# A change to a kernel

A Trainium2 kernel in raw Bass. Each change is traced through the code before it is run; then its result is given, and at the end why.

## The inputs

From the reference program:

~~~python
kernel_name = 'mk_seq_postln_d1_jaxref_r4_98ecc4'
~~~

The reference program's inputs, by name, type and shape:

~~~text
L0_attn_hidden: float32 [8, 512, 512]
L0_attn_time_decay: float32 [512]
L0_attn_time_first: float32 [512]
L0_attn_time_mix_key: float32 [1, 1, 512]
L0_attn_time_mix_value: float32 [1, 1, 512]
L0_attn_time_mix_receptance: float32 [1, 1, 512]
L0_attn_Wk: float32 [512, 512]
L0_attn_Wv: float32 [512, 512]
L0_attn_Wr: float32 [512, 512]
L0_attn_Wo: float32 [512, 512]
L0_ffn_router_w: float32 [8, 512]
L0_ffn_down_w: float32 [8, 16, 512]
L0_ffn_up_w: float32 [8, 512, 16]
~~~

## The kernel

This version passes the check below. Parts that the changes do not touch are left out, as marked.

~~~python
from contextlib import ExitStack
import concourse.bass as bass
from concourse import mybir
F32 = mybir.dt.float32
F32R = mybir.dt.float32r
ALU = mybir.AluOpType
ACT = mybir.ActivationFunctionType
AX = mybir.AxisListType
NB, T, H = 8, 512, 512
C = H // 128
NT = T // 128
E, I = 8, 16
EI = E * I
HD = EI + E
# ... lines 15 to 20 stand in the diff
        def sb(name, shape, dt=F32):
            return ctx.enter_context(nc.sbuf_tensor(name, shape, dt))
        def bank(name, n=1):
            return ctx.enter_context(nc.psum_tensor(name, [128, 512 * n], F32))
        def sem(name):
# ... lines 26 to 53 stand in the diff
        HS = sb("HS", [128, NT, HD])
        AGT = sb("AGT", [128, T])
        GS = sb("GS", [128, 3, NT * E])
        GM = sb("GM", [128, 3, NT])
        LN = [[sb(f"ST{i}", [128, NT, 6]), sb(f"MV{i}", [128, NT, 2]), sb(f"LV{i}", [128, NT]),
               sb(f"RS{i}", [128, NT]), sb(f"NM{i}", [128, NT])] for i in range(2)]
        PK, PR = bank("PK"), bank("PR")
        PV = [bank("PV0"), bank("PV1")]
        PY = bank("PY", 2)
        PX = [bank("PX0"), bank("PX1")]
        TD, TF, NTD, CC, NCC = (CST[:, i, :] for i in range(5))
# ... lines 65 to 73 stand in the diff
        SLOTS = range(U + 11)
        def unit(u):
            return 0 <= u < U
        def batch(b):
# ... lines 78 to 163 stand in the diff
                    eng.wait_ge(q["rw"], C * (b + 1))
                    eng.wait_ge(q["hc"], b)
                    if b == 0:
                        eng.wait_ge(q["wo"], 16)
                if n >= 2:
# ... lines 169 to 175 stand in the diff
                b, n = divmod(t, NT)
                if t == 0:
                    eng.wait_ge(q["idn"], 1)
                if n == 0:
                    eng.wait_ge(q["res2"], NT * b)
                if n >= 2:
                    eng.wait_ge(q["x1t"], t - 1)
                eng.wait_ge(q["nrm"], t + 1)
                for c in range(C):
                    last = eng.transpose(PX[t % 2][:, 128 * c:128 * c + 128],
                                         XN[b % 2][:, n, 128 * c:128 * c + 128], IDN[:, :])
                last.then_inc(q["tr"], 1)
            def hidden(t):
                b, n = divmod(t, NT)
                if t == 0:
                    eng.wait_ge(q["dr"], 16)
                if n == 0:
                    eng.wait_ge(q["res"], NT * (b + 1))
                eng.wait_ge(q["x1t"], t + 1)
                o = 512 * (n // 2) + HD * (n % 2)
                for c in range(C):
                    last = eng.matmul(PY[:, o:o + HD], X1T[:, c, 128 * n:128 * n + 128], DR[:, c, :],
                                      start=(c == 0), stop=(c == C - 1))
                last.then_inc(q["h"], 1)
            def ffn_turn(b):
                eng.wait_ge(q["agd"], b + 1)
                for n in range(NT):
                    last = eng.transpose(PX[0][:, 128 * n:128 * n + 128], S2[:, 128 * n:128 * n + 128],
                                         IDN[:, :])
                last.then_inc(q["agt"], 1)
            def ffn_up(t):
                b, n = divmod(t, NT)
                if t == 0:
                    eng.wait_ge(q["up"], 16)
                eng.wait_ge(q["agc"], b + 1)
                if n >= 2:
                    eng.wait_ge(q["res2"], t - 1)
                eng.matmul(PX[(n + 1) % 2][:, :], AGT[:, 128 * n:128 * n + 128], UP[:, :],
                           start=True, stop=True).then_inc(q["up_"], 1)
            for s in SLOTS:
                b, j = divmod(s, C)
                t1, t2, t3 = (NT * (b - i) for i in (1, 2, 3))
# ... lines 218 to 264 stand in the diff
                act("ex1", ex[:, 0:2, :], ex[:, 0:2, :], ACT.Exp, scale=-1.0)
                eng.wait_ge(q["rl"], 4 * u + 4)
                act("ex2", ex[:, 2:4, :], ex[:, 2:4, :], ACT.Exp, scale=-1.0)
            def receptance(u):
                eng.wait_ge(q["r"], u + 1)
                if u >= 2:
                    eng.wait_ge(q["q"], u - 1)
                act("ab", TT[u % 2][:, :], PR[:, :], ACT.Abs)
                if u >= 2:
                    eng.wait_ge(q["rw"], u - 1)
                act("n", NN[u % 2][:, :], PR[:, :], ACT.Relu, scale=-1.0)
                eng.wait_ge(q["ab"], u + 1)
                act("t", TT[u % 2][:, :], TT[u % 2][:, :], ACT.Exp, scale=-1.0)
            def log_g(u):
                eng.wait_ge(q["g"], u + 1)
                act("ln", TT[u % 2][:, :], TT[u % 2][:, :], ACT.Ln)
# ... lines 281 to 293 stand in the diff
                eng.wait_ge(q["ag" + x_], NT * (b + 1))
# ... lines 295 to 306 stand in the diff
                eng.wait_ge(q["tr"], t + 1)
                if n == 0:
                    eng.wait_ge(q["agt"], b)
                act("x1t", X1T[:, :, 128 * n:128 * n + 128],
                    PX[t % 2][:, :].rearrange("p (c t) -> p c t", c=C), ACT.Copy)
            def ffn_copy(b):
                eng.wait_ge(q["h"], NT * (b + 1))
                eng.wait_ge(q["agd"], b)
                act("hc", HS[:, :, :].rearrange("p (a n) h -> p a (n h)", a=2),
                    PY[:, :].rearrange("p (a h) -> p a h", a=2)[:, :, 0:2 * HD], ACT.Copy)
            def ffn_in(b):
                hid = HS[:, :, 0:EI]
# ... lines 319 to 321 left out
                act("sn", s2, hid, ACT.Relu, scale=-1.0)
                eng.wait_ge(q["sa"], b + 1)
                act("se", S1, S1, ACT.Exp, scale=-1.0)
                eng.wait_ge(q["gd"], b + 1)
                act("gx", GS[:, 0, :], GS[:, 0, :], ACT.Exp)
                eng.wait_ge(q["se"], b + 1)
                act("sl", S1, S1, ACT.Ln, bias=ONE)
            def ffn_mid(b):
                eng.wait_ge(q["sq"], b + 1)
                act("sg", S1, S1, ACT.Exp, scale=-1.0)
            def ffn_out(b):
                eng.wait_ge(q["agt"], b + 1)
                eng.wait_ge(q["up_"], NT * b)
# ... lines 335 to 379 stand in the diff
        def _(eng):
            def scan_max(u):
                j = u % C
                eng.wait_ge(q["k"], u + 1)
                eng.wait_ge(q["w"], u)
                eng.tensor_tensor_scan(M[:, 1:T + 1], TD[:, j:j + 1].to_broadcast([128, T]), PK[:, :], NEG,
                                       ALU.add, ALU.max).then_inc(q["m"], 1)
# ... lines 387 to 458 stand in the diff
            def residual(t, k):
                x_ = "2" if k else ""
                b, n = divmod(t, NT)
# ... lines 462 to 468 stand in the diff
                    eng.wait_ge(q["up_"], t + 1)
                    y = PX[(n + 1) % 2][:, :]
                eng.tensor_tensor(xn, xn, y, ALU.add).then_inc(q["res" + x_], 1)
            def stats(t, k):
                x_ = "2" if k else ""
                b, n = divmod(t, NT)
                st, mv, *_ = LN[k]
                xn = XN[b % 2][:, n, :]
                eng.wait_ge(q["res" + x_], t + 1)
                eng.bn_stats(st[:, n, :], xn).then_inc(q["st" + x_], 1)
            def moments(t, k):
                x_ = "2" if k else ""
                b, n = divmod(t, NT)
                st, mv, *_ = LN[k]
                eng.wait_ge(q["st" + x_], t + 1)
                if n == 0:
                    eng.wait_ge(q["lv" + x_], b)
                eng.bn_aggr(mv[:, n, :], st[:, n, :]).then_inc(q["ag" + x_], 1)
            def offsets(b, k):
                x_ = "2" if k else ""
                _, mv, _, rs, nm = LN[k]
                eng.wait_ge(q["rs" + x_], b + 1)
                eng.wait_ge(q["nrm" + x_], NT * b)
                eng.scalar_tensor_tensor(out=nm[:, :], in0=mv[:, :, 0], scalar=-1.0, in1=rs[:, :],
                                         op0=ALU.mult, op1=ALU.mult).then_inc(q["nm" + x_], 1)
# ... lines 494 to 497 left out
            def gate_max(b):
# ... lines 499 to 501 left out
            def gate_less(b):
                lg = HS[:, :, EI:HD]
                eng.wait_ge(q["gm"], b + 1)
                eng.tensor_tensor(row(0), lg, over(GM[:, 0, :]), ALU.subtract).then_inc(q["gd"], 1)
            def gate_top(b):
                def pick(k):
                    return row(1).unsqueeze(k).to_broadcast([128, NT, E, E])
                gt, eq = (g.rearrange("p (n e f) -> p n e f", n=NT, e=E) for g in (GT, EQ))
                tri = TRI[:, :].rearrange("p (e f) -> p e f", e=E).unsqueeze(1).to_broadcast([128, NT, E, E])
                def total():
                    eng.wait_ge(q["gx"], b + 1)
                    eng.tensor_reduce(GM[:, 1, :], row(0), AX.X, ALU.add).then_inc(q["gs"], 1)
                def inverse():
                    eng.wait_ge(q["gs"], b + 1)
                    eng.reciprocal(GM[:, 2, :], GM[:, 1, :]).then_inc(q["gr"], 1)
                def weights():
                    eng.wait_ge(q["gr"], b + 1)
                    eng.tensor_tensor(row(1), row(0), over(GM[:, 2, :]), ALU.mult).then_inc(q["gw"], 1)
                def equal():
                    eng.wait_ge(q["gw"], b + 1)
                    eng.tensor_tensor(eq, pick(2), pick(3), ALU.is_equal).then_inc(q["ge"], 1)
                def greater():
                    eng.tensor_tensor(gt, pick(2), pick(3), ALU.is_gt).then_inc(q["gt"], 1)
                def earlier():
                    if b == 0:
                        eng.wait_ge(q["tri"], 16)
                    eng.wait_ge(q["ge"], b + 1)
                    eng.tensor_tensor(eq, eq, tri, ALU.mult).then_inc(q["gq"], 1)
                def ahead():
                    eng.wait_ge(q["gq"], b + 1)
                    eng.wait_ge(q["gt"], b + 1)
                    eng.tensor_tensor(GT, GT, EQ, ALU.add).then_inc(q["ga"], 1)
                def rank():
                    eng.wait_ge(q["ga"], b + 1)
                    eng.tensor_reduce(row(2), gt, AX.X, ALU.add).then_inc(q["gk"], 1)
                def top():
                    eng.wait_ge(q["gk"], b + 1)
                    eng.scalar_tensor_tensor(out=GS[:, 2, :], in0=GS[:, 2, :], scalar=2.0, in1=GS[:, 1, :],
                                             op0=ALU.is_lt, op1=ALU.mult).then_inc(q["gg"], 1)
                return [total, inverse, weights, equal, greater, earlier, ahead, rank, top]
            def silu_log(b):
                eng.wait_ge(q["sl"], b + 1)
                eng.wait_ge(q["sn"], b + 1)
                eng.tensor_tensor(S1, S1, S2, ALU.add).then_inc(q["sq"], 1)
            def silu(b):
                s1 = S1.rearrange("p (n h) -> p n h", n=NT)
                eng.wait_ge(q["sg"], b + 1)
                eng.tensor_tensor(s1, s1, HS[:, :, 0:EI], ALU.mult).then_inc(q["sh"], 1)
            def silu_gate(b):
                eng.wait_ge(q["sh"], b + 1)
                eng.wait_ge(q["gg"], b + 1)
                a = S1.rearrange("p (n i) -> p n i", i=I)
                o = S2.rearrange("p (n i) -> p n i", i=I)
                eng.tensor_tensor(o, a, GS[:, 2, :].unsqueeze(2).to_broadcast([128, NT * E, I]), ALU.mult)\
                   .then_inc(q["agd"], 1)
            def slot(s):
                b, j = divmod(s, C)
                t1, t2, t3 = (NT * (b - i) for i in (1, 2, 3))
# ... lines 560 to 642 stand in the diff
        @block.gpsimd
# ... lines 644 to 689 stand in the diff
                    denominator(s - 1)
                if j == 3 and batch(b + 1):
                    lows(b + 1, 1)
def kernel(L0_attn_hidden, L0_attn_time_decay, L0_attn_time_first, L0_attn_time_mix_key,
           L0_attn_time_mix_value, L0_attn_time_mix_receptance, L0_attn_Wk, L0_attn_Wv, L0_attn_Wr,
           L0_attn_Wo, L0_ffn_router_w, L0_ffn_down_w, L0_ffn_up_w):
    import numpy as np
    import concourse.bacc as bacc
    from concourse.bass_utils import run_bass_kernel_spmd
    x = np.ascontiguousarray(L0_attn_hidden)
    rows = [np.asarray(a).reshape(C, 128) for a in
            (L0_attn_time_decay, L0_attn_time_first, L0_attn_time_mix_key, L0_attn_time_mix_value,
             L0_attn_time_mix_receptance)]
    down = np.asarray(L0_ffn_down_w).reshape(EI, H)
    arrays = {
        "x": x,
        "xt": np.ascontiguousarray(x.transpose(0, 2, 1)),
        "vec": np.ascontiguousarray(np.stack(rows).transpose(2, 0, 1)),
        "wk": np.ascontiguousarray(L0_attn_Wk),
        "wv": np.ascontiguousarray(L0_attn_Wv),
        "wr": np.ascontiguousarray(L0_attn_Wr),
        "wo": np.ascontiguousarray(L0_attn_Wo),
        "dr": np.ascontiguousarray(np.concatenate([down, np.asarray(L0_ffn_router_w)]).T),
        "up": np.ascontiguousarray(np.asarray(L0_ffn_up_w).transpose(0, 2, 1).reshape(EI, H)),
        "tri": np.broadcast_to(np.tril(np.ones((E, E), np.float32), -1).reshape(1, E * E), (128, E * E)).copy(),
# ... lines 715 to 718 left out
    out = nc.dram_tensor("out_0", (NB, T, H), F32, kind="ExternalOutput").ap()
# ... lines 720 to 722 left out
~~~

## The check

Each version is built for the chip and then run in the instruction-level simulator with its race detector on. The run must end, and the outputs must be finite and agree with the reference within bounds. A version can fail by a data race, a semaphore race, a deadlock, NaN or inf, wrong values, a read of memory that it has not written, or a refusal by the build. The simulator fills memory that was never written with NaN and refuses most reads of bytes that still belong to an earlier tile.

## Change 1, to the kernel above

~~~diff
--- before.py
+++ after.py
@@ -15,6 +15,8 @@
 U = NB * C
 NEG = -1e38
 EPS = 1e-5
+NKT = 3
+NRW = 7
 TABLES = "natural_log_exp_and_others"
 def rwkv_moe_postln(nc, x, xt, vec, wk, wv, wr, wo, dr, up, tri, out):
     with ExitStack() as ctx:
@@ -26,28 +28,27 @@
             return ctx.enter_context(nc.semaphore(name))
         WKH, WKL = sb("WKH", [128, C, H], F32R), sb("WKL", [128, C, H], F32R)
         WVH, WVL = sb("WVH", [128, C, H], F32R), sb("WVL", [128, C, H], F32R)
-        WR, WO = sb("WR", [128, C, H]), sb("WO", [128, C, H])
+        WRH, WRL = sb("WRH", [128, C, H], F32R), sb("WRL", [128, C, H], F32R)
+        WO = sb("WO", [128, C, H])
         DR = sb("DR", [128, C, HD])
         UP = sb("UP", [128, H])
         IDN = sb("IDN", [128, 128])
         TRI = sb("TRI", [128, E * E])
         VEC = sb("VEC", [128, 5, C])
         CST = sb("CST", [128, 6, C])
-        XT = [sb(f"XT{i}", [128, C, T + 1]) for i in range(2)]
+        XT = sb("XT", [128, C, T + 1])
         XN = [sb(f"XN{i}", [128, NT, H]) for i in range(2)]
         D = sb("D", [128, C, T])
-        KT = [sb(f"KT{i}", [128, T]) for i in range(2)]
+        KT = [sb(f"KT{i}", [128, T]) for i in range(NKT)]
         KH, KL = sb("KH", [128, C, T], F32R), sb("KL", [128, C, T], F32R)
         VH, VL = sb("VH", [128, C, T], F32R), sb("VL", [128, C, T], F32R)
-        REC = sb("REC", [128, C, T])
+        RH, RL = sb("RH", [128, C, T], F32R), sb("RL", [128, C, T], F32R)
         M = sb("M", [128, T + 1])
-        W = [sb(f"W{i}", [128, T]) for i in range(2)]
         EX = [sb(f"EX{i}", [128, 4, T]) for i in range(2)]
-        NUM = [sb(f"NUM{i}", [128, T + 1]) for i in range(2)]
-        DEN = [sb(f"DEN{i}", [128, T + 1]) for i in range(2)]
+        NUM, DEN = sb("NUM", [128, T + 1]), sb("DEN", [128, T + 1])
         TT = [sb(f"TT{i}", [128, T]) for i in range(2)]
         NN = [sb(f"NN{i}", [128, T]) for i in range(2)]
-        RW = [sb(f"RW{i}", [128, C, T]) for i in range(2)]
+        RW = [sb(f"RW{i}", [128, T]) for i in range(NRW)]
         X1T = sb("X1T", [128, C, T])
         S1, S2 = X1T[:, 0, :], X1T[:, 1, :]
         GT, EQ = X1T[:, 2, 0:256], X1T[:, 2, 256:512]
@@ -65,9 +66,9 @@
         ONE, EPC = CST[:, 5, 0:1], CST[:, 5, 1:2]
         def sems(names):
             return {n: sem("s_" + n) for n in names.split()}
-        q = sems("vec wst0 wst1 wr wo dr up tri out0 out1 out2 out3 xt0 xt1 xn0 xn1 xn2 xn3 "
-                 "cst cm idn etd td cc hw lw z0 "
-                 "d kt hi lo rec k v r m w rl ex1 ex2 den p dd num a bb c e ab n t g ln q f rw "
+        q = sems("vec ws0 ws1 ws2 wo dr up tri out0 out1 out2 out3 xt0 xt1 xt2 xt3 xn0 xn1 xn2 xn3 xm0 xm1 xm2 xm3 "
+                 "cst cm idn etd td cc hw lw z0 z1 "
+                 "d kt hi lo k v r m w rl ex1 ex2 den p dd num a bb c e ab n t g ln q f rw "
                  "wo_ res st ag lv rs nm nrm tr x1t h hc gx gm gd gr gs gw gt ge gq ga gk gg "
                  "sa se sl sn sq sg sh agd agt agc up_ res2 st2 ag2 lv2 rs2 nm2 nrm2")
         block = ctx.enter_context(nc.Block())
@@ -78,86 +79,78 @@
             return 0 <= b < NB
         @block.sync
         def _(eng):
-            def load_xt(b):
-                if b >= 2:
-                    eng.wait_ge(q["rec"], C * (b - 1))
-                eng.dma_start(XT[b % 2][:, :, 1:T + 1], xt[b].rearrange("(c p) t -> p c t", p=128))\
-                   .then_inc(q[f"xt{b % 2}"], 16)
+            def load_xt(b, c):
+                if b:
+                    eng.wait_ge(q["kt"], 3 * C * (b - 1) + 2 * C + c + 1)
+                eng.dma_start(XT[:, c, 1:T + 1], xt[b, 128 * c:128 * c + 128, :]).then_inc(q[f"xt{c}"], 16)
             def load_xn(b, n):
                 if b >= 2:
                     eng.wait_ge(q[f"out{n}"], 16 * (b - 1))
-                eng.dma_start(XN[b % 2][:, n, :], x[b, 128 * n:128 * n + 128, :]).then_inc(q[f"xn{n}"], 16)
+                eng.dma_start(XN[b % 2][:, n, :], x[b, 128 * n:128 * n + 128, :])\
+                   .then_inc(q[f"x{'nm'[b % 2]}{n}"], 16)
             def store(b, n):
                 eng.wait_ge(q["nrm2"], NT * b + n + 1)
                 eng.dma_start(out[b, 128 * n:128 * n + 128, :], XN[b % 2][:, n, :]).then_inc(q[f"out{n}"], 16)
             def load_w(dst, src, s):
                 eng.dma_start(dst[:, :, :], src.rearrange("(c p) n -> p c n", p=128)).then_inc(q[s], 16)
             eng.dma_start(VEC[:, :, :], vec).then_inc(q["vec"], 16)
-            load_xt(0)
-            load_w(RW[0], wk, "wst0")
-            load_w(RW[1], wv, "wst1")
-            load_w(WR, wr, "wr")
-            load_xt(1)
+            load_xt(0, 0)
+            load_xt(0, 1)
+            load_w(X1T, wk, "ws0")
+            load_xt(0, 2)
+            load_xt(0, 3)
+            load_w(XN[0], wv, "ws1")
+            load_w(XN[1], wr, "ws2")
             load_w(WO, wo, "wo")
             load_w(DR, dr, "dr")
             eng.dma_start(UP[:, :], up).then_inc(q["up"], 16)
             eng.dma_start(TRI[:, :], tri).then_inc(q["tri"], 16)
-            for b in range(2):
+            for i in range(2):
+                eng.wait_ge(q["lw"], i + 2)
                 for n in range(NT):
-                    load_xn(b, n)
-            for b in range(NB):
-                if b + 2 < NB:
-                    load_xt(b + 2)
-                if b >= 2:
+                    load_xn(i, n)
+            for b in range(NB + 3):
+                if b + 1 < NB:
+                    for c in range(C):
+                        load_xt(b + 1, c)
+                if b >= 3:
                     for n in range(NT):
-                        store(b - 2, n)
-                    for n in range(NT):
-                        load_xn(b, n)
-            for b in (NB - 2, NB - 1):
-                for n in range(NT):
-                    store(b, n)
+                        store(b - 3, n)
+                        if b - 1 < NB:
+                            load_xn(b - 1, n)
             for n in range(NT):
                 eng.wait_ge(q[f"out{n}"], 16 * NB)
         @block.tensor
         def _(eng):
-            def split(dst, ah, al, bh, bl, j):
+            def split(dst, weights, high, low, u, which):
+                b, j = divmod(u, C)
                 o = slice(128 * j, 128 * j + 128)
-                terms = [(ah, bh), (al, bh), (ah, bl)]
-                for i, (w_, m_) in enumerate(terms):
-                    for c in range(C):
-                        last = eng.matmul(dst[:, :], w_[:, c, o], m_[:, c, :],
-                                          start=(i == 0 and c == 0), stop=(i == 2 and c == C - 1))
+                wh, wl = weights
+                if u == 0:
+                    eng.wait_ge(q["hw"], which + 1)
+                if j == 0:
+                    eng.wait_ge(q["hi"], C * (3 * b + which + 1))
+                for c in range(C):
+                    eng.matmul(dst[:, :], wh[:, c, o], high[:, c, :], start=(c == 0), stop=False)
+                if u == 0:
+                    eng.wait_ge(q["lw"], which + 1)
+                for c in range(C):
+                    eng.matmul(dst[:, :], wl[:, c, o], high[:, c, :], start=False, stop=False)
+                if j == 0:
+                    eng.wait_ge(q["lo"], C * (3 * b + which + 1))
+                for c in range(C):
+                    last = eng.matmul(dst[:, :], wh[:, c, o], low[:, c, :], start=False, stop=(c == C - 1))
                 return last
             def key(u):
-                b, j = divmod(u, C)
-                if u == 0:
-                    eng.wait_ge(q["hw"], 1)
-                    eng.wait_ge(q["lw"], 1)
-                if j == 0:
-                    eng.wait_ge(q["lo"], 8 * b + C)
-                eng.wait_ge(q["w"], u)
-                split(PK, WKH, WKL, KH, KL, j).then_inc(q["k"], 1)
+                eng.wait_ge(q["rl"], 4 * u)
+                split(PK, (WKH, WKL), KH, KL, u, 0).then_inc(q["k"], 1)
             def value(u):
-                b, j = divmod(u, C)
-                if u == 0:
-                    eng.wait_ge(q["hw"], 2)
-                    eng.wait_ge(q["lw"], 2)
-                if j == 0:
-                    eng.wait_ge(q["lo"], 8 * b + 2 * C)
                 if u >= 2:
-                    eng.wait_ge(q["p"], u - 1)
-                split(PV[u % 2], WVH, WVL, VH, VL, j).then_inc(q["v"], 1)
+                    eng.wait_ge(q["c"], u - 1)
+                split(PV[u % 2], (WVH, WVL), VH, VL, u, 1).then_inc(q["v"], 1)
             def rec(u):
-                b, j = divmod(u, C)
-                if u == 0:
-                    eng.wait_ge(q["wr"], 16)
-                if j == 0:
-                    eng.wait_ge(q["rec"], C * (b + 1))
                 eng.wait_ge(q["n"], u)
-                for c in range(C):
-                    last = eng.matmul(PR[:, :], WR[:, c, 128 * j:128 * j + 128], REC[:, c, :],
-                                      start=(c == 0), stop=(c == C - 1))
-                last.then_inc(q["r"], 1)
+                split(PR, (WRH, WRL), RH, RL, u, 2).then_inc(q["r"], 1)
             def project(t):
                 b, n = divmod(t, NT)
                 if n == 0:
@@ -169,7 +162,7 @@
                     eng.wait_ge(q["res"], t - 1)
                 for c in range(C):
                     last = eng.matmul(PY[:, 512 * (t % 2):512 * (t % 2) + 512],
-                                      RW[b % 2][:, c, 128 * n:128 * n + 128], WO[:, c, :],
+                                      RW[(C * b + c) % NRW][:, 128 * n:128 * n + 128], WO[:, c, :],
                                       start=(c == 0), stop=(c == C - 1))
                 last.then_inc(q["wo_"], 1)
             def turn(t):
@@ -218,47 +211,52 @@
                 one, two, three = (batch(b - i) for i in (1, 2, 3))
                 if unit(s):
                     key(s)
+                if j == 2 and one:
+                    project(t1)
+                if j == 3 and one:
+                    project(t1 + 2)
                 if j == 0 and three:
-                    ffn_turn(b - 3)
-                if j in (2, 3) and one:
-                    project(t1 + 2 * (j - 2))
+                    ffn_up(t3 + 2)
                 if unit(s):
                     value(s)
+                if j == 2 and one:
+                    project(t1 + 1)
+                if j == 3 and two:
+                    ffn_turn(b - 2)
                 if j == 0 and three:
-                    ffn_up(t3)
-                    ffn_up(t3 + 1)
+                    ffn_up(t3 + 3)
+                if j == 0 and two:
+                    project(t2 + 3)
+                if unit(s):
+                    rec(s)
                 if j == 1 and two:
                     turn(t2)
                     turn(t2 + 1)
-                if j in (2, 3) and one:
-                    project(t1 + 2 * (j - 2) + 1)
-                if unit(s):
-                    rec(s)
-                if j == 0 and three:
-                    ffn_up(t3 + 2)
-                    ffn_up(t3 + 3)
-                if j == 1 and two:
                     turn(t2 + 2)
+                    hidden(t2)
                     turn(t2 + 3)
-                    for n in range(NT):
+                    for n in range(1, NT):
                         hidden(t2 + n)
+                if j == 3 and two:
+                    ffn_up(t2)
+                    ffn_up(t2 + 1)
         @block.scalar
         def _(eng):
             eng.preload_act_table_set(TABLES)
             def act(s, *a, **k):
                 eng.activation(*a, **k).then_inc(q[s], 1)
             def decay_gates(u):
-                j, w, ex = u % C, W[u % 2], EX[u % 2]
+                j, w, ex = u % C, PK[:, :], EX[u % 2]
                 eng.wait_ge(q["w"], u + 1)
                 if u >= 2:
-                    eng.wait_ge(q["c"], u - 1)
-                    eng.wait_ge(q["e"], u - 1)
+                    eng.wait_ge(q["a"], u - 1)
+                    eng.wait_ge(q["g"], u - 1)
                 if u == 0:
                     eng.wait_ge(q["cc"], 2)
-                act("rl", ex[:, 0, :], w[:, :], ACT.Relu, bias=NCC[:, j:j + 1])
-                act("rl", ex[:, 1, :], w[:, :], ACT.Relu, bias=CC[:, j:j + 1], scale=-1.0)
-                act("rl", ex[:, 2, :], w[:, :], ACT.Relu)
-                act("rl", ex[:, 3, :], w[:, :], ACT.Relu, scale=-1.0)
+                act("rl", ex[:, 0, :], w, ACT.Relu, bias=NCC[:, j:j + 1])
+                act("rl", ex[:, 1, :], w, ACT.Relu, bias=CC[:, j:j + 1], scale=-1.0)
+                act("rl", ex[:, 2, :], w, ACT.Relu)
+                act("rl", ex[:, 3, :], w, ACT.Relu, scale=-1.0)
             def decay_exps(u):
                 ex = EX[u % 2]
                 eng.wait_ge(q["rl"], 4 * u + 2)
@@ -281,13 +279,14 @@
             def factor(u):
                 eng.wait_ge(q["q"], u + 1)
                 act("f", NN[u % 2][:, :], NN[u % 2][:, :], ACT.Exp, scale=-1.0)
-            def highs(b, val):
-                for c in range(C):
-                    i = 8 * b + C * val + c
+            def highs(b, which):
+                dst, free = ((KH, "k"), (VH, "v"), (RH, "r"))[which]
+                for c in range(C):
+                    i = C * (3 * b + which) + c
                     eng.wait_ge(q["kt"], i + 1)
                     if c == 0:
-                        eng.wait_ge(q["v" if val else "k"], C * b)
-                    act("hi", (VH if val else KH)[:, c, :], KT[i % 2][:, :], ACT.Copy)
+                        eng.wait_ge(q[free], C * b)
+                    act("hi", dst[:, c, :], KT[i % NKT][:, :], ACT.Copy)
             def rstd(b, k):
                 x_ = "2" if k else ""
                 _, mv, lv, rs, _ = LN[k]
@@ -295,12 +294,11 @@
                 act("lv" + x_, lv[:, :], mv[:, :, 1], ACT.Ln, bias=EPC)
                 eng.wait_ge(q["lv" + x_], b + 1)
                 act("rs" + x_, rs[:, :], lv[:, :], ACT.Exp, scale=-0.5)
-            def normalise(b, k):
-                x_ = "2" if k else ""
-                _, _, _, rs, nm = LN[k]
-                eng.wait_ge(q["nm" + x_], b + 1)
+            def normalise(b):
+                _, _, _, rs, nm = LN[0]
+                eng.wait_ge(q["nm"], b + 1)
                 for n in range(NT):
-                    act("nrm" + x_, XN[b % 2][:, n, :], XN[b % 2][:, n, :], ACT.Identity,
+                    act("nrm", XN[b % 2][:, n, :], XN[b % 2][:, n, :], ACT.Identity,
                         bias=nm[:, n:n + 1], scale=rs[:, n:n + 1])
             def turned(t):
                 b, n = divmod(t, NT)
@@ -335,45 +333,43 @@
                 act("agc", AGT[:, :], PX[0][:, :], ACT.Copy)
             eng.wait_ge(q["vec"], 16)
             act("etd", NTD, VEC[:, 0, :], ACT.Exp)
-            eng.wait_ge(q["wst0"], 16)
-            act("hw", WKH[:, :, :], RW[0][:, :, :], ACT.Copy)
-            highs(0, 0)
-            eng.wait_ge(q["wst1"], 16)
-            act("hw", WVH[:, :, :], RW[1][:, :, :], ACT.Copy)
-            highs(0, 1)
+            for i, (stage, high) in enumerate(((X1T, WKH), (XN[0], WVH), (XN[1], WRH))):
+                eng.wait_ge(q[f"ws{i}"], 16)
+                act("hw", high[:, :, :], stage[:, :, :], ACT.Copy)
+                highs(0, i)
             for s in SLOTS:
                 b, j = divmod(s, C)
                 one, two, three = (batch(b - i) for i in (1, 2, 3))
                 if unit(s - 2):
                     log_g(s - 2)
-                if j == 1 and two:
-                    normalise(b - 2, 0)
                 if unit(s - 1):
                     receptance(s - 1)
                 if unit(s - 2):
                     factor(s - 2)
-                if j == 0 and three:
-                    ffn_out(b - 3)
+                if j == 0 and b and batch(b):
+                    highs(b, 2)
                 if j == 2 and two:
+                    ffn_copy(b - 2)
                     ffn_in(b - 2)
+                if j == 1 and three:
+                    rstd(b - 3, 1)
+                if j == 1 and two:
+                    rstd(b - 2, 0)
                 if unit(s):
                     decay_gates(s)
                 if j == 3 and batch(b + 1):
                     highs(b + 1, 0)
                 if unit(s):
                     decay_exps(s)
-                if j == 0 and two:
-                    rstd(b - 2, 0)
-                if j == 1 and three:
-                    rstd(b - 3, 1)
+                if j == 1 and two:
+                    normalise(b - 2)
                 if j == 1 and two:
                     for n in range(NT):
                         turned(NT * (b - 2) + n)
-                    ffn_copy(b - 2)
                 if j == 2 and two:
                     ffn_mid(b - 2)
-                if j == 2 and three:
-                    normalise(b - 3, 1)
+                if j == 3 and two:
+                    ffn_out(b - 2)
                 if j == 3 and batch(b + 1):
                     highs(b + 1, 1)
         @block.vector
@@ -387,72 +383,61 @@
             def lead(u):
                 j = u % C
                 eng.wait_ge(q["m"], u + 1)
-                if u >= 2:
-                    eng.wait_ge(q["rl"], 4 * (u - 1))
-                    eng.wait_ge(q["c"], u - 1)
-                eng.scalar_tensor_tensor(out=W[u % 2][:, :], in0=PK[:, :], scalar=VEC[:, 1, j:j + 1],
+                eng.scalar_tensor_tensor(out=PK[:, :], in0=PK[:, :], scalar=VEC[:, 1, j:j + 1],
                                          in1=M[:, 0:T], op0=ALU.add, op1=ALU.subtract).then_inc(q["w"], 1)
             def scan_den(u):
-                ex, den = EX[u % 2], DEN[u % 2]
+                ex = EX[u % 2]
                 eng.wait_ge(q["ex1"], u + 1)
-                eng.tensor_tensor_scan(den[:, 1:T + 1], ex[:, 0, :], ex[:, 1, :], 0.0, ALU.mult, ALU.add)\
+                eng.wait_ge(q["e"], u)
+                eng.tensor_tensor_scan(DEN[:, 1:T + 1], ex[:, 0, :], ex[:, 1, :], 0.0, ALU.mult, ALU.add)\
                    .then_inc(q["den"], 1)
-            def value_now(u):
-                eng.wait_ge(q["v"], u + 1)
-                eng.wait_ge(q["ex2"], u + 1)
-                eng.tensor_tensor(W[u % 2][:, :], EX[u % 2][:, 3, :], PV[u % 2][:, :], ALU.mult)\
-                   .then_inc(q["bb"], 1)
             def value_kept(u):
                 ex = EX[u % 2]
+                eng.wait_ge(q["v"], u + 1)
                 eng.wait_ge(q["den"], u + 1)
                 eng.tensor_tensor(ex[:, 1, :], ex[:, 1, :], PV[u % 2][:, :], ALU.mult).then_inc(q["p"], 1)
+            def value_now(u):
+                pv = PV[u % 2]
+                eng.wait_ge(q["ex2"], u + 1)
+                eng.tensor_tensor(pv[:, :], EX[u % 2][:, 3, :], pv[:, :], ALU.mult).then_inc(q["bb"], 1)
             def past_den(u):
-                den = DEN[u % 2]
-                eng.tensor_tensor(den[:, 0:T], EX[u % 2][:, 2, :], den[:, 0:T], ALU.mult).then_inc(q["dd"], 1)
+                eng.wait_ge(q["den"], u + 1)
+                eng.wait_ge(q["ex2"], u + 1)
+                eng.tensor_tensor(DEN[:, 0:T], EX[u % 2][:, 2, :], DEN[:, 0:T], ALU.mult).then_inc(q["dd"], 1)
             def scan_num(u):
                 ex = EX[u % 2]
+                eng.wait_ge(q["rw"], u)
+                eng.memset(NUM[:, 0:1], 0.0).then_inc(q["z1"], 1)
                 eng.wait_ge(q["p"], u + 1)
-                eng.tensor_tensor_scan(NUM[u % 2][:, 1:T + 1], ex[:, 0, :], ex[:, 1, :], 0.0, ALU.mult, ALU.add)\
+                eng.tensor_tensor_scan(NUM[:, 1:T + 1], ex[:, 0, :], ex[:, 1, :], 0.0, ALU.mult, ALU.add)\
                    .then_inc(q["num"], 1)
             def past_num(u):
-                num = NUM[u % 2]
                 eng.wait_ge(q["num"], u + 1)
-                eng.tensor_tensor(num[:, 0:T], EX[u % 2][:, 2, :], num[:, 0:T], ALU.mult).then_inc(q["a"], 1)
+                eng.wait_ge(q["z1"], u + 1)
+                eng.tensor_tensor(NUM[:, 0:T], EX[u % 2][:, 2, :], NUM[:, 0:T], ALU.mult).then_inc(q["a"], 1)
             def numerator(u):
-                num = NUM[u % 2]
                 eng.wait_ge(q["a"], u + 1)
                 eng.wait_ge(q["bb"], u + 1)
-                eng.tensor_tensor(num[:, 0:T], num[:, 0:T], W[u % 2][:, :], ALU.add).then_inc(q["c"], 1)
+                eng.tensor_tensor(NUM[:, 0:T], NUM[:, 0:T], PV[u % 2][:, :], ALU.add).then_inc(q["c"], 1)
             def gate(u):
                 eng.wait_ge(q["e"], u + 1)
                 eng.wait_ge(q["t"], u + 1)
-                eng.scalar_tensor_tensor(out=TT[u % 2][:, :], in0=TT[u % 2][:, :], scalar=1.0,
-                                         in1=DEN[u % 2][:, 0:T], op0=ALU.add, op1=ALU.mult)\
-                   .then_inc(q["g"], 1)
+                eng.scalar_tensor_tensor(out=TT[u % 2][:, :], in0=TT[u % 2][:, :], scalar=1.0, in1=EX[u % 2][:, 3, :],
+                                         op0=ALU.add, op1=ALU.mult).then_inc(q["g"], 1)
             def weigh(u):
                 b, j = divmod(u, C)
                 eng.wait_ge(q["f"], u + 1)
                 eng.wait_ge(q["c"], u + 1)
-                if j == 0 and b >= 2:
-                    eng.wait_ge(q["wo_"], NT * (b - 1))
-                if u == 0:
-                    eng.wait_ge(q["lw"], 2)
-                eng.tensor_tensor(RW[b % 2][:, j, :], NUM[u % 2][:, 0:T], NN[u % 2][:, :], ALU.mult)\
-                   .then_inc(q["rw"], 1)
+                if u >= NRW:
+                    eng.wait_ge(q["wo_"], NT * ((u - NRW) // C + 1))
+                eng.tensor_tensor(RW[u % NRW][:, :], NUM[:, 0:T], NN[u % 2][:, :], ALU.mult).then_inc(q["rw"], 1)
             def mix(b, which, c):
-                i = 8 * b + C * which + c
+                i = C * (3 * b + which) + c
                 eng.wait_ge(q["d"], C * b + c + 1)
-                if which < 2:
-                    if i >= 2:
-                        eng.wait_ge(q["lo"], i - 1)
-                    dst, s = KT[i % 2][:, :], "kt"
-                else:
-                    if c == 0:
-                        eng.wait_ge(q["r"], C * b)
-                    dst, s = REC[:, c, :], "rec"
-                eng.scalar_tensor_tensor(out=dst, in0=D[:, c, :], scalar=VEC[:, 2 + which, c:c + 1],
-                                         in1=XT[b % 2][:, c, 0:T], op0=ALU.mult, op1=ALU.add)\
-                   .then_inc(q[s], 1)
+                if i >= NKT:
+                    eng.wait_ge(q["lo"], i - NKT + 1)
+                eng.scalar_tensor_tensor(out=KT[i % NKT][:, :], in0=D[:, c, :], scalar=VEC[:, 2 + which, c:c + 1],
+                                         in1=XT[:, c, 0:T], op0=ALU.mult, op1=ALU.add).then_inc(q["kt"], 1)
             def mixes(b, which):
                 for c in range(C):
                     mix(b, which, c)
@@ -462,7 +447,7 @@
                 st, mv, *_ = LN[k]
                 xn = XN[b % 2][:, n, :]
                 if k == 0:
-                    eng.wait_ge(q[f"xn{n}"], 16 * (b + 1))
+                    eng.wait_ge(q[f"x{'nm'[b % 2]}{n}"], 16 * (b // 2 + 1))
                     eng.wait_ge(q["wo_"], t + 1)
                     y = PY[:, 512 * (t % 2):512 * (t % 2) + 512]
                 else:
@@ -560,83 +545,83 @@
                 one, two, three, new = batch(b - 1), batch(b - 2), batch(b - 3), batch(b + 1)
                 first, early, late, last = [], [], [], []
                 if j == 0:
-                    if two:
-                        first += [(residual, t2 + 2, 0), (residual, t2 + 3, 0)]
                     if b and batch(b):
                         first += [(mix, b, 2, c) for c in range(C)]
                     if two:
-                        early += [(stats, t2 + 2, 0), (stats, t2 + 3, 0), (moments, t2 + 2, 0), (moments, t2 + 3, 0)]
+                        early += [(residual, t2 + 2, 0), (stats, t2, 0), (stats, t2 + 1, 0), (stats, t2 + 2, 0)]
                     if three:
-                        late += [(residual, t3, 1), (residual, t3 + 1, 1)]
-                        last += [(residual, t3 + 2, 1), (residual, t3 + 3, 1)]
+                        late += [(residual, t3 + 2, 1), (residual, t3 + 3, 1), (stats, t3, 1), (stats, t3 + 1, 1)]
+                        last += [(stats, t3 + 2, 1), (stats, t3 + 3, 1)]
+                    if two:
+                        last += [(moments, t2 + n, 0) for n in range(3)]
+                    if three:
+                        last += [(moments, t3 + n, 1) for n in range(NT)]
                 if j == 1:
                     if two:
-                        first += [(offsets, b - 2, 0)]
+                        first += [(residual, t2 + 3, 0), (stats, t2 + 3, 0)]
+                        first += [(moments, t2 + 3, 0)]
                     if three:
-                        first += [(stats, t3 + n, 1) for n in range(NT)]
-                        early += [(moments, t3 + n, 1) for n in range(NT)]
-                        last += [(offsets, b - 3, 1)]
-                if j == 2 and two:
-                    first += [(gate_max, b - 2), (gate_less, b - 2)]
-                    early += [(f,) for f in gate_top(b - 2)]
-                    late += [(silu_log, b - 2), (silu, b - 2)]
-                    last += [(silu_gate, b - 2)]
+                        first += [(offsets, b - 3, 1)]
+                    if two:
+                        early += [(offsets, b - 2, 0)]
+                if j == 2:
+                    if two:
+                        first += [(gate_max, b - 2), (gate_less, b - 2)]
+                        early += [(f,) for f in gate_top(b - 2)]
+                        late += [(silu_log, b - 2), (silu, b - 2)]
+                        last += [(silu_gate, b - 2)]
+                    if one:
+                        last += [(residual, t1, 0), (residual, t1 + 1, 0)]
                 if j == 3:
-                    if one:
-                        first += [(residual, t1, 0), (residual, t1 + 1, 0)]
                     if new:
                         early += [(mix, b + 1, 0, c) for c in range(C)]
-                        last += [(mix, b + 1, 1, c) for c in range(C)]
-                    if one:
-                        last += [(stats, t1, 0), (stats, t1 + 1, 0), (moments, t1, 0), (moments, t1 + 1, 0)]
-                now = unit(s)
-                old = [(f, s - 1) for f in (scan_den, value_now, value_kept, past_den, scan_num)] if unit(s - 1) else []
-                keep = len(first) - (1 if j == 3 or (j == 0 and b) else 0)
-                yield from first[:keep]
+                        late += [(mix, b + 1, 1, c) for c in range(2)]
+                        last += [(mix, b + 1, 1, c) for c in range(2, C)]
+                    if two:
+                        last += [(residual, t2, 1), (residual, t2 + 1, 1)]
+                now, old = unit(s), unit(s - 1)
+                yield from first
                 if now:
                     yield scan_max, s
-                yield from first[keep:]
-                if now:
                     yield lead, s
-                if j == 2:
-                    for n in range(max(len(old), len(early))):
-                        yield from early[n:n + 1]
-                        yield from old[n:n + 1]
-                else:
+                if j == 3 or j == 0:
                     yield from early
-                    yield from old
+                    early = []
+                steps = [(f, s - 1) for f in (scan_den, value_kept, value_now, past_den)] if old else []
                 if unit(s - 2):
-                    yield weigh, s - 2
-                elif late:
-                    yield late.pop(0)
-                if unit(s - 1):
+                    steps.append((weigh, s - 2))
+                if old:
+                    steps += [(scan_num, s - 1)]
+                for n in range(max(len(steps), len(early))):
+                    yield from steps[n:n + 1]
+                    yield from early[n:n + 1]
+                yield from late[:1]
+                if old:
                     yield past_num, s - 1
-                yield from late
-                if unit(s - 1):
+                yield from late[1:]
+                if old:
                     yield numerator, s - 1
                 yield from last[:1]
-                if unit(s - 1):
+                if old:
                     yield gate, s - 1
                 yield from last[1:]
             eng.memset(M[:, 0:1], NEG).then_inc(q["z0"], 1)
-            for i in range(2):
-                eng.memset(NUM[i][:, 0:1], 0.0).then_inc(q["z0"], 1)
-                eng.memset(DEN[i][:, 0:1], 0.0).then_inc(q["z0"], 1)
+            eng.memset(DEN[:, 0:1], 0.0).then_inc(q["z0"], 1)
             eng.memset(ONE, 1.0).then_inc(q["z0"], 1)
             eng.memset(EPC, EPS).then_inc(q["z0"], 1)
-            eng.wait_ge(q["z0"], 7)
+            eng.wait_ge(q["z0"], 4)
             eng.wait_ge(q["etd"], 1)
             eng.tensor_scalar(TD, NTD, -1.0, None, ALU.mult).then_inc(q["td"], 1)
             eng.wait_ge(q["td"], 1)
             eng.tensor_tensor(CC, TD, VEC[:, 1, :], ALU.add).then_inc(q["cc"], 1)
             eng.wait_ge(q["cc"], 1)
             eng.tensor_scalar(NCC, CC, -1.0, None, ALU.mult).then_inc(q["cc"], 1)
-            mixes(0, 0)
-            for i, (h, l) in enumerate(((WKH, WKL), (WVH, WVL))):
+            stages = ((X1T, WKH, WKL), (XN[0], WVH, WVL), (XN[1], WRH, WRL))
+            for i, (stage, high, low) in enumerate(stages):
+                mixes(0, i)
                 eng.wait_ge(q["hw"], i + 1)
-                eng.tensor_tensor(l[:, :, :], RW[i][:, :, :], h[:, :, :].bitcast(F32), ALU.subtract)\
+                eng.tensor_tensor(low[:, :, :], stage[:, :, :], high[:, :, :].bitcast(F32), ALU.subtract)\
                    .then_inc(q["lw"], 1)
-                mixes(0, i + 1)
             for s in SLOTS:
                 for f, *a in slot(s):
                     f(*a)
@@ -644,46 +629,56 @@
         def _(eng):
             def difference(b, c):
                 if b == 0 and c == 0:
-                    eng.wait_ge(q["cm"], 2)
-                if c == 0:
-                    eng.wait_ge(q[f"xt{b % 2}"], 16 * (b // 2 + 1))
-                    eng.wait_ge(q["rec"], C * b)
-                eng.tensor_tensor(D[:, c, :], XT[b % 2][:, c, 1:T + 1], XT[b % 2][:, c, 0:T], ALU.subtract)\
-                   .then_inc(q["d"], 1)
-            def lows(b, val):
-                hi, lo = (VH, VL) if val else (KH, KL)
-                for c in range(C):
-                    i = 8 * b + C * val + c
+                    eng.wait_ge(q["cm"], 1)
+                eng.wait_ge(q[f"xt{c}"], 16 * (b + 1))
+                if b:
+                    eng.wait_ge(q["kt"], 3 * C * (b - 1) + 2 * C + c + 1)
+                eng.tensor_tensor(D[:, c, :], XT[:, c, 1:T + 1], XT[:, c, 0:T], ALU.subtract).then_inc(q["d"], 1)
+            def lows(b, which):
+                hi, lo = ((KH, KL), (VH, VL), (RH, RL))[which]
+                for c in range(C):
+                    i = C * (3 * b + which) + c
                     eng.wait_ge(q["hi"], i + 1)
-                    eng.tensor_tensor(lo[:, c, :], KT[i % 2][:, :], hi[:, c, :].bitcast(F32), ALU.subtract)\
+                    eng.tensor_tensor(lo[:, c, :], KT[i % NKT][:, :], hi[:, c, :].bitcast(F32), ALU.subtract)\
                        .then_inc(q["lo"], 1)
             def denominator(u):
                 eng.wait_ge(q["dd"], u + 1)
                 eng.wait_ge(q["ex2"], u + 1)
-                eng.tensor_tensor(DEN[u % 2][:, 0:T], DEN[u % 2][:, 0:T], EX[u % 2][:, 3, :], ALU.add)\
-                   .then_inc(q["e"], 1)
+                eng.wait_ge(q["bb"], u + 1)
+                e2 = EX[u % 2][:, 3, :]
+                eng.tensor_tensor(e2, DEN[:, 0:T], e2, ALU.add).then_inc(q["e"], 1)
             def exponent(u):
                 eng.wait_ge(q["ln"], u + 1)
                 eng.wait_ge(q["n"], u + 1)
                 eng.tensor_tensor(NN[u % 2][:, :], TT[u % 2][:, :], NN[u % 2][:, :], ALU.add)\
                    .then_inc(q["q"], 1)
-            for i in range(2):
-                eng.memset(XT[i][:, :, 0:1], 0.0).then_inc(q["cm"], 1)
+            def normalise(b):
+                _, _, _, rs, nm = LN[1]
+                eng.wait_ge(q["nm2"], b + 1)
+                for n in range(NT):
+                    xn = XN[b % 2][:, n, :]
+                    eng.tensor_scalar(xn, xn, rs[:, n:n + 1], nm[:, n:n + 1], ALU.mult, ALU.add)\
+                       .then_inc(q["nrm2"], 1)
+            eng.memset(XT[:, :, 0:1], 0.0).then_inc(q["cm"], 1)
             for c in range(C):
                 difference(0, c)
-            lows(0, 0)
-            lows(0, 1)
+            for i in range(3):
+                lows(0, i)
             eng.memset(IDN[:, :], 0.0).then_inc(q["cm"], 1)
-            eng.wait_ge(q["cm"], 3)
+            eng.wait_ge(q["cm"], 2)
             eng.affine_select(out=IDN[:, :], in_=IDN[:, :], compare_op=ALU.not_equal, fill=1.0, base=0,
                               pattern=[[-1, 128]], channel_multiplier=1).then_inc(q["idn"], 1)
             for s in SLOTS:
                 b, j = divmod(s, C)
                 if unit(s - 2):
                     exponent(s - 2)
-                if j < 3 and batch(b + 1):
-                    for c in ((0, 1), (2,), (3,))[j]:
-                        difference(b + 1, c)
+                if j == 0 and b and batch(b):
+                    lows(b, 2)
+                if j == 1 and batch(b - 3):
+                    normalise(b - 3)
+                if j in (1, 2) and batch(b + 1):
+                    difference(b + 1, 2 * j - 2)
+                    difference(b + 1, 2 * j - 1)
                 if j == 3 and batch(b + 1):
                     lows(b + 1, 0)
                 if unit(s - 1):
~~~

### Trace

1. Hunks in order.
 - Header: `NKT = 3`, `NRW = 7`.
 - Buffers: `WRH/WRL` and `RH/RL` are new, `XT`, `NUM`, `DEN` become single, `W` and `REC` go, `RW` is seven [128, T] slots.
 - Semaphores: `ws0-2`, `xt2-3`, `xm0-3`, `z1` are new; `rec`, `wr`, `wst*` go.
 - Sync: per-chunk x loads, weights staged in `X1T` and `XN`, new store/load loop.
 - Tensor: `split` carries the waits, `rec` is split, `key` waits on `rl`, `value` on `c`, slots are reordered.
 - Scalar: decay gates read `PK`, `highs` takes three kinds, the second normalise leaves.
 - Vector: `lead` in place in `PK`, `value_now` in place in `PV`, a memset of `NUM`, gate reads `EX[...,3]`, new slot lists.
 - GpSimd: `lows` of three kinds, `denominator` into `EX`, `normalise` of the second norm.

2. Space per partition in bytes. Six weights 49152, `WO` 8192, `DR` 2176, `UP` 2048, `IDN` 512, `TRI` 256, `VEC`+`CST` 176, `XT` 8208, `XN` 16384, `D` 8192, `KT` 6144, six K/V/R halves 49152, `M` 2052, `EX` 16384, `NUM`+`DEN` 4104, `TT`+`NN` 8192, `RW` 14336, `X1T` 8192, `HS` 2176, `AGT` 2048, `GS`+`GM` 432, `LN` 352. The sum is 208860 against about 208 KiB. It leaves about 4,000 bytes, more than small paddings need. PSUM is unchanged at 8 banks. About a hundred semaphores stand against the 256 on the core, of which some are reserved.

3. Staging. Is a stage overwritten too early? `load_xn(i, n)` follows `wait_ge(q["lw"], i + 2)`. lw 2 is the subtract reading `XN[0]`, lw 3 the one reading `XN[1]`, each after its `hw`. `X1T` is next written by `turned` in slot 9, after `nm`, which vector produces long after lw 1. Closed.

4. Prologue progress. `mix(0,0,3)` has i=3 and needs lo>=1: scalar does hw 1, then hi 1, then `lows`. `mix(0,1,3)`, i=7, needs lo>=5, hence hi 5, after hw 2, which needs only `ws1`. `mix(0,2,3)`, i=11, needs lo>=9, after hw 3. Vector waits hw 3 only after these mixes. `z0` has four increments (M, DEN, ONE, EPC), matching 4. `cm` has two, matching 2. No cycle.

5. `XT` and `D`. `load_xt(1, c)` waits kt >= 8+c+1, which is mix(0,2,c), the last reader of chunk c; that mix waited `d`. `difference` carries the same kt wait for `D`. The kt order is (b,0),(b,1) in slot j=3 and (b,2) in j=0, the same order as `highs` and `lows`. Column 0 of `XT` is never loaded over. `KT[i % 3]` waits lo >= i-2, which is lows(i-3), itself behind hi(i-3).

6. Do the mixes deadlock in a steady slot? Slot 4: mix(1,2,3), i=23, needs lo>=21, so hi>=21. Scalar issues `highs(1, 2)` before `decay_gates(4)`, and its r>=4 comes from slot 3. GpSimd needs ln(2), first in scalar's slot 4, and n(2). Slot 3: mix(1,0,3) needs lo>=13; `highs(1,0)` follows `decay_gates(3)`, whose `w` comes from `lead(3)`, issued before `early`. The last mix(1,1,3) needs lo>=17; gpsimd first runs `denominator(2)`, whose dd(2) is already in `steps`. It flows.

7. `PK`. k(u), then `scan_max`, then `lead` waits m and overwrites `PK`, then four gate reads, then `key(u+1)` waits rl >= 4(u+1). Each access is chained. `lead` has one PSUM input and fp32 output, which is legal.

8. `PV`. `value_kept(u)` reads it, and `value_now(u)` writes it with no wait on `p`. Is this a race? It is a write after a read on one VectorE queue; the Trainium skill's PSUM page calls VectorE's queue strict FIFO, and its VectorE page warns only of reads after writes. `numerator` waits bb before reading the product; `value(u)` waits c >= u-1, numerator(u-2). The exposure remains small.

9. `EX`. `decay_gates(u)` waits a and g >= u-1. a(u-2) follows num, p and den; g(u-2) follows e(u-2), which waited bb, dd and ex2. All readers are covered, including the in-place sum in `EX[:,3]`. Slot s needs gate(s-2), which belongs to vector's slot s-1.

10. `DEN` and `NUM`. `scan_den(u)` waits e>=u, denominator(u-1). The `NUM` memset waits rw>=u, weigh(u-1), and `weigh` stands before `scan_num` in `steps`. `past_num` waits z1 and num. `DEN` column 0 starts at 0, and multiplying by a finite gate keeps it 0. The gate forms (1+exp)·total from `EX[:,3]`; the final value is the same formula.

11. `RW` ring. weigh(7), slot 9, waits wo_>=4; project(3) is in slot 8 before `rec(8)`. For u=10 the wait is still batch 0; for u=31, (24//4+1)*4=28, batch 6, with project(27) in slot 32 before vector's slot 33. `project` indexes `(C * b + c) % NRW`, equal to u % 7.

12. `PY`. project(t) for n=2,3 waits res >= t-1; those residuals are at the end of j=2. `hidden` waits all residuals of its batch, the last in `first` of j=1. Batch b+1's project waits hc, from `ffn_copy` at j=2 before scalar's `decay_gates`; the copy needs h from slot j=1 and agd of the batch before. No cycle.

13. `PX`. `ffn_turn(b-2)` at j=3 follows every x1t through `hidden`. `ffn_up` n=0 takes PX1; n=1 takes PX0 after agc. n=2,3 at j=0 wait residuals issued last in j=3. `turn` at j=1 waits all four res2, the last two issued late in j=0. Scalar's `ffn_out` waits agt from tensor, which does not wait for `highs(b+1,1)`. Closed.

14. Second norm. `rstd(B,1)` on scalar overwrites `rs`, now read by gpsimd's `normalise(B-1)`, and no `nrm2` wait is printed there. Is it ordered? After normalise(B-1), in the same slot gpsimd runs `denominator`, giving e, then gate, then g, which scalar's `log_g` waits for, four slots before `rstd(B,1)`. Each Q7 core finishes its own share before the next instruction and e completes over all cores. So it is ordered, while `nm` has `wait_ge(q["nrm2"], NT * b)`. The scalars are [128,1] fp32 in SBUF, legal for GpSimd.

15. Output and reload. Iteration b: store(b-3) waits nrm2 from slot 4b+1, and load_xn(b-1) waits out >= 16(b-2), all earlier stores. residual(b-1) comes in slot 4b+2. Batch 2 uses `xn` count 32 = 16*(2//2+1); batch 1 uses `xm` 16. The last iteration b=10 stores batch 7, normalised in slot 41 of 0..42. Both loops reach the end.

16. Weighing. No cycle, overwritten buffer or uninitialised read was found. The riskiest accesses are the in-place `value_now` after `value_kept`, with no wait on `p`, and `rs` of the second norm, closed by `eng.wait_ge(q["g"], u + 1)` in `log_g` behind `denominator`. Lines left out concern parts untouched. The forecast is a pass, with a data race as the leftover risk.

Verdict before the run: it passes the check (chance of passing: 82 in 100).

### Result

The version failed with a data race.

~~~text
RaceCondition: Single-core race (core 0)
WRITE(RS1) without proper synchronization with prior op READ(RS1) which is Pool instruction #224, but this WRITE is only synchronized with Pool instructions through #223.
Prior Instruction I-6040 :  PL TensorScalarPtr out=[dt.float32@XN1_set+1536:[[2048, 128], [1, 512]]] in=[dt.float32@XN1_set+1536:[[2048, 128], [1, 512]], dt.float32@RS1_set+3:[[4, 128], [1, 1]], dt.float32@NM1_set+3:[[4, 128], [1, 1]]] op0=AluOpType.mult reverse0=False op1=AluOpType.add reverse1=False apply_transpose=False is_tensor_scalar_addr=False is_scalar_tensor_tensor=False is_tensor_tensor_scan=False negate_second_output=False  update:S[s_nrm2]++1
Current Instruction I-3380 : ACT Activation wait:S[s_lv2]>=7 out=[dt.float32@RS1_set:[[4, 128], [1, 4]]] in=[dt.float32@LV1_set:[[4, 128], [1, 4]], 0, -0.5, 0] func=ActivationFunctionType.Exp  update:S[s_rs2]++1
~~~

## Trying a fix

ScalarE writes `RS1` in the `Exp` of `rstd(6, 1)`, since its wait is `s_lv2>=7`. GpSimd reads it at column 3, on `XN1`, in `normalise(5)`: Pool #224. The change moved this normalise to GpSimd, but `rstd` got no wait for it. Step 14 relies on a later `denominator` reaching scalar through `g`. With `U` = 32 the last is `denominator(31)` in slot 32; `normalise(5)` runs in slot 33 and `rstd(6, 1)` in slot 37. Synchronization through #223 comes from `residual(30, 0)`: its `load_xn(7, 2)` waits for `store(5, 2)`. Nothing covers n=3. The repair must supply all `nrm2` increments of the previous batch before `rs` is overwritten. The wait in `offsets` comes too late for that, so it belongs before the `Exp`. `rstd(7, 1)` has the same gap.

~~~diff
--- before.py
+++ after.py
@@ -294,4 +294,5 @@
                 act("lv" + x_, lv[:, :], mv[:, :, 1], ACT.Ln, bias=EPC)
                 eng.wait_ge(q["lv" + x_], b + 1)
+                eng.wait_ge(q["nrm" + x_], NT * b)
                 act("rs" + x_, rs[:, :], lv[:, :], ACT.Exp, scale=-0.5)
             def normalise(b):
~~~

For batch 6 the new wait is `nrm2` >= 24, which includes n=3 of `normalise(5)`; for batch 7 it is 28. That normalise stands four slots earlier and needs only the previous `nm2`, so no cycle arises. For the first norm scalar waits for its own increments, issued earlier. No buffer or semaphore is added. The remaining risk is a second race in the tail slots, where the unit chains have ended; the printed waits show none. Chance of passing: 88 in 100.

The patched version passed the check.

The run confirms that the one added wait closes the reported race and that no deadlock or second fault follows in the check; the patched version was not run on a chip. The patch cures the fault. It gives up only the overlap of the `rs` write with the previous normalise, which was the race, and keeps the whole change. For the first norm, the wait repeats what `offsets` already asks of `nrm`.

## Why change 1 failed

The architecture page of the Trainium skill gives the rule: each engine has its own instruction stream, and only semaphores order one against another. Before the change both the second normalise and the next `rstd` stood on scalar, where `ag2`, which `rstd` waits for, followed through `up_` from scalar's own `agc`, issued after that normalise; this kept the read ahead of the write. A chip lacks the order too; a late read would take the next batch's scale.

The trace in hindsight. Step 14 asked the right question and closed it wrongly: "After normalise(B-1), in the same slot gpsimd runs `denominator`". It was assumed for all batches. The call is guarded by `unit(s - 1)`. `normalise(B-1)` runs in slot 4(B+2)+1, so the denominator there is unit 4(B+2), which exists only up to B=5. Trying B=6 and B=7 in the printed slot loop would have shown the gap, and step 15 already places batch 7's normalise in slot 41.

The distance is also off by one: `log_g` of that unit comes one slot after the denominator, three slots before `rstd(B,1)`. Step 16 then leaned on this chain as the closing line for `rs`.

The wait that step 14 quoted, `wait_ge(q["nrm2"], NT * b)`, is in `offsets`, after the `rs` write, so it protects `nm` only.

To carry over. When a read moves to another engine and its buffer is protected only through a side chain of pipelined units, run that chain for the last batches, where the `unit(...)` guards stop issuing it. A wait ahead of the write of one operand (`nm`) does not cover another operand (`rs`) whose write comes before that wait.
